# A change to a kernel

A Trainium2 kernel in raw Bass. Each change is traced through the code before it is run; then its result is given, and at the end why.

## The inputs

From the reference program:

~~~python
kernel_name = 'mk_cond_resid_d4_seqx_r4_f9c2e6'
~~~

The reference program's inputs, by name, type and shape:

~~~text
x: float32 [2, 1024, 256]
cond_64: float32 [2, 64]
fside_16xSxS_0: float32 [16, 1024, 1024]
mask_BxS_bf1: bool [2, 1024]
mask_BxS_bk0: bool [2, 1024]
L0_cond_wt: float32 [8, 256]
L0_cond_wg: float32 [8, 64]
L0_cond_w_gate: float32 [8, 256, 128]
L0_cond_w_up: float32 [8, 256, 128]
L0_cond_w_down: float32 [8, 128, 256]
L0_cond_sw_gate: float32 [256, 256]
L0_cond_sw_up: float32 [256, 256]
L0_cond_sw_down: float32 [256, 256]
L1_cond_g_norm: float32 [256]
L1_cond_Wq: float32 [256, 1024]
L1_cond_Wkv: float32 [256, 128]
L1_cond_q_scale: float32 [64]
L1_cond_k_scale: float32 [64]
L1_cond_null_attn_bias: float32 [16]
L1_cond_w0: float32 [1, 256]
L1_cond_b0: float32 [256]
L1_cond_g0: float32 [256]
L1_cond_w1: float32 [256, 256]
L1_cond_b1: float32 [256]
L1_cond_g1: float32 [256]
L1_cond_w2: float32 [256, 16]
L1_cond_b2: float32 [16]
L1_cond_Wout: float32 [1024, 256]
L1_cond_g_out: float32 [256]
L2_cond_g_in: float32 [256]
L2_cond_null_attn_bias: float32 [16]
L2_cond_Wq: float32 [256, 1024]
L2_cond_Wkv: float32 [256, 128]
L2_cond_Wo: float32 [1024, 256]
L2_cond_g_out: float32 [256]
L3_cond_g_norm: float32 [256]
L3_cond_Wq: float32 [256, 1024]
L3_cond_Wkv: float32 [256, 128]
L3_cond_q_scale: float32 [64]
L3_cond_k_scale: float32 [64]
L3_cond_null_attn_bias: float32 [16]
L3_cond_w0: float32 [1, 256]
L3_cond_b0: float32 [256]
L3_cond_g0: float32 [256]
L3_cond_w1: float32 [256, 256]
L3_cond_b1: float32 [256]
L3_cond_g1: float32 [256]
L3_cond_w2: float32 [256, 16]
L3_cond_b2: float32 [16]
L3_cond_Wout: float32 [1024, 256]
L3_cond_g_out: float32 [256]
~~~

## The kernel

This version passes the check below. Parts that the changes do not touch are left out, as marked.

~~~python
from contextlib import ExitStack, contextmanager
from itertools import count
import numpy as np
import concourse.bass as bass
from concourse import mybir
F32 = mybir.dt.float32
FR = mybir.dt.float32r
U8 = mybir.dt.uint8
U32 = mybir.dt.uint32
ALU = mybir.AluOpType
ACT = mybir.ActivationFunctionType
AX = mybir.AxisListType
P = 128
B, S, D = 2, 1024, 256
NT = S // P
NTT = B * NT
KD = D // P
H, DH = 16, 64
NPAIR = H // 2
# ... lines 20 to 22 left out
BANK = 512
BIG = 1e30
EPS = 1e-5
# ... lines 26 to 28 left out
    places, at = [], 0
    for width in widths:
        at = 0 if at + width > 4 * S else at
        places.append(at)
        at += width
    last = []
    for u, width in enumerate(widths):
        before = [n for n in range(u - len(widths), u)
                  if places[n] < places[u] + width and places[u] < places[n] + widths[n]]
# ... lines 38 to 40 left out
BIAS_AT, BIAS_AFTER = bias_places()
# ... lines 42 to 56 left out
    def __init__(self, eng, sem, start=0):
        self.eng, self.sem, self.start, self.n = eng, sem, start, 0
    def step(self, instruction):
        instruction.then_inc(self.sem, 1)
        self.n += 1
    def settle(self):
        self.eng.wait_ge(self.sem, self.start + self.n)
# ... lines 64 to 68 left out
class Place:
    def __init__(self, sems, marks, half, turn, per_half, size, pairs):
        self.sems, self.marks, self.half, self.turn, self.per_half = sems, marks, half, turn, per_half
        self.size, self.pairs = size, pairs
    def wait(self, eng, name, n):
        mark = self.marks[name]
        eng.wait_ge(self.sems[name], self.turn * mark + (self.half * self.per_half * mark + mark + n))
    def wait_loads(self, eng, name, per_turn, n):
        eng.wait_ge(self.sems[name], self.turn * per_turn + (self.half * self.per_half * per_turn + n))
# ... lines 78 to 97 left out
    for half in range(B):
# ... lines 99 to 114 left out
def tensors(nc):
    serial = next(SERIAL)
    with ExitStack() as stack:
        def sb(name, shape, dt=F32):
            return stack.enter_context(nc.sbuf_tensor(f"{name}_{serial}", shape, dt))
        def ps(name, shape, dt=F32):
            return stack.enter_context(nc.psum_tensor(f"{name}_{serial}", shape, dt))
# ... lines 122 to 124 left out
def f32(ap):
    return ap.bitcast(F32)
def three_products(eng, out, left, right, start, stop):
    pairs = ((0, 0), (0, 1), (1, 0))
    for n, (a, b) in enumerate(pairs):
        last = eng.matmul(out, left[a], right[b], start=start and n == 0, stop=stop and n == len(pairs) - 1)
    return last
def moe_route(nc, t, x, wt_t, cond_t, wg_t):
    CH = B * S // BANK
    TPC = NTT // CH
    NTR = 4
    names = ["w_in", "x_tr", "x_hi", "x_lo", "w_hl", "cond_mm", "lt", "lt_copy", "logits", "dve", "exp_in", "exp_out"]
    names += [f"x_in{c}" for c in range(CH)] + ["select_in"]
    with tensors(nc) as (sb, ps):
        ebc = sb("route_ebc", [P, NPAIR + 1, P])
        wt = sb("route_wt", [P, KD, E])
        wt_h, wt_l = (sb(f"route_wt_{n}", [P, KD, P], FR) for n in "hl")
# ... lines 142 to 155 left out
        tr = [ps(f"route_tr{n}", [P, BANK])[:, 0:KD * P] for n in range(NTR)]
# ... lines 157 to 159 left out
        with Phase(nc, t, names) as (block, s):
            @block.sync
            def _(eng):
                eng.dma_start(t["ident"][:], t["in_ident"]).then_inc(s["w_in"], 16)
# ... lines 164 to 209 left out
            def _(eng):
                for n in range(NTT):
                    eng.wait_ge(s["x_tr"], n + 1)
                    eng.activation(t["xt_h"][:, :, n * P:(n + 1) * P],
                                   tr[n % NTR].rearrange("p (k i) -> p k i", k=KD), ACT.Copy).then_inc(s["x_hi"], 1)
# ... lines 215 to 217 left out
                eng.activation(score[:], shifted[:], ACT.Exp).then_inc(s["exp_out"], 1)
            @block.vector
            def _(eng):
# ... lines 221 to 227 left out
                eng.tensor_tensor(wt_l[:, :, 0:E], wt[:], f32(wt_h[:, :, 0:E]), ALU.subtract).then_inc(s["w_hl"], 1)
# ... lines 229 to 231 left out
                def mean_logits(c):
                    eng.wait_ge(s["lt"], c + 1)
                    b = c * BANK // S
                    eng.tensor_scalar(lts[:, c * BANK:(c + 1) * BANK], lt[c % 2][0:E, :], cond_l[:, b:b + 1], 0.5,
                                      ALU.add, ALU.mult).then_inc(s["lt_copy"], 1)
                for n in range(NTT):
                    eng.wait_ge(s["x_hi"], n + 1)
                    eng.tensor_tensor(t["xt_l"][:, :, n * P:(n + 1) * P],
                                      tr[n % NTR].rearrange("p (k i) -> p k i", k=KD),
                                      f32(t["xt_h"][:, :, n * P:(n + 1) * P]), ALU.subtract).then_inc(s["x_lo"], 1)
# ... lines 242 to 252 left out
                eng.tensor_tensor(shifted[:], logits[:], top[:, :, 0:1].to_broadcast([P, NTT, E]),
                                  ALU.subtract).then_inc(s["exp_in"], 1)
# ... lines 255 to 263 left out
                def normalize(eps):
                    own.step(eng.tensor_reduce(total[:], score[:], AX.X, ALU.add))
                    own.settle()
                    if eps:
                        own.step(eng.tensor_scalar(total[:], total[:], eps, None, ALU.add))
                        own.settle()
                    own.step(eng.reciprocal(inv[:], total[:]))
                    own.settle()
# ... lines 272 to 282 left out
def moe_experts(nc, t, w_gate, w_up, w_down):
# ... lines 284 to 291 left out
    with tensors(nc) as (sb, ps):
        raw = sb("moe_raw", [P, PAR, WC])
        wh, wl = (sb(f"moe_w{n}", [P, PAR, WC], FR) for n in "hl")
# ... lines 295 to 297 left out
        hid_h, hid_l = (sb(f"moe_hid_{n}", [P, 2, BANK], FR) for n in "hl")
# ... lines 299 to 307 left out
        with Phase(nc, t, names) as (block, s):
            def load(eng, unit, q):
                one = bass.ds(unit, 1)
                for src, at in ((w_gate, 0), (w_up, KD * M)):
                    eng.dma_start(raw[:, q, at:at + KD * M].rearrange("p (k m) -> p k m", k=KD),
                                  src[one, :, :].rearrange("o (k p) m -> p (o k) m", p=P)).then_inc(s[f"w_in{q}"], 16)
                eng.dma_start(raw[:, q, 2 * KD * M:WC],
                              w_down[one, :, :].rearrange("o p d -> p (o d)")).then_inc(s[f"w_in{q}"], 16)
            @block.sync
            def _(eng):
                with eng.Fori(0, NU // PAR) as it:
                    turn = Turns(s, it, marks)
                    for q in range(PAR):
                        turn.wait(eng, "w_split", q + 1 - PAR)
# ... lines 322 to 325 left out
            def _(eng):
                def gate_up(turn, c):
                    q, tok = c // NC % PAR, c % NC
                    if c % NC == 0:
                        turn.wait(eng, "w_split", c // NC + 1)
# ... lines 331 to 347 left out
                def step(it, c, has):
                    turn = Turns(s, it, marks)
                    if has(c + 1, TURN):
                        gate_up(turn, c + 1)
                    if has(c - 1, TURN):
                        down_of(turn, c - 1)
# ... lines 354 to 356 left out
            def _(eng):
                def step(it, c, has):
                    if not has(c, TURN):
                        return
                    turn = Turns(s, it, marks)
                    turn.wait(eng, "gu", c + 1)
                    turn.wait(eng, "hidden", c - 1)
                    eng.activation(slope[:, c % 2, :], gate[c % 2][:], ACT.Copy, scale=0.01).then_inc(s["slope"], 1)
                    turn.wait(eng, "hidden", c + 1)
                    turn.wait(eng, "down", c - 1)
                    eng.activation(hid_h[:, c % 2, :], hid[:, c % 2, :], ACT.Copy).then_inc(s["hid_hi"], 1)
# ... lines 368 to 370 left out
            def _(eng):
                start(eng, s, marks, "hid_lo")
                with eng.Fori(0, NU // PAR) as it:
                    turn = Turns(s, it, marks)
                    for c in range(TURN):
                        turn.wait(eng, "hid_hi", c + 1)
                        eng.tensor_tensor(hid_l[:, c % 2, :], hid[:, c % 2, :], f32(hid_h[:, c % 2, :]),
                                          ALU.subtract).then_inc(s["hid_lo"], 1)
            @block.vector
            def _(eng):
                def split(turn, it, unit):
# ... lines 382 to 391 left out
                    eng.tensor_tensor(wl[:, q, :], raw[:, q, :], f32(wh[:, q, :]), ALU.subtract
                                      ).then_inc(s["w_split"], 1)
# ... lines 394 to 401 left out
                def add_down(turn, c):
# ... lines 403 to 405 left out
                    for i in range(TPC):
                        n = (c % NC) * TPC + i
                        last = eng.scalar_tensor_tensor(t["x"][:, n, :], down[c % 2][:, i, :], unit_w[:, q, n:n + 1],
                                                        t["x"][:, n, :], ALU.mult, ALU.add)
                    last.then_inc(s["added"], 1)
                def step(it, c, has):
                    turn = Turns(s, it, marks)
                    if has(c, TURN):
                        hidden(turn, c)
                    if has(c - 2, TURN):
                        add_down(turn, c - 2)
                    if c % NC == 2 and has(c // NC + 1, PAR):
                        split(turn, it, c // NC + 1)
                start(eng, s, marks, "w_split", "leaky", "w_hi", "hidden", "added")
                run(eng, step, *RUN)
                eng.wait_ge(s["added"], TURN * (NU // PAR + 1))
# ... lines 422 to 430 stand in the diff
        wx = sb("lw_wx", [P, KD, 2 * P])
        gain = sb("lw_gain", [P, KD])
        k0 = sb("lw_k0", [P, DH])
        k0n = sb("lw_k0n", [P, DH])
# ... lines 435 to 439 left out
        mask8 = sb("lw_mask8", [B, S], U8)
        pen = sb("lw_pen", [B, S])
        pen_r = sb("lw_pen_r", [B, S], FR)
        v0m = t["v0m"]
# ... lines 444 to 464 stand in the diff
                def load(name, dst, src):
                    eng.dma_start(dst, src).then_inc(s[name], 16)
                if normed:
# ... lines 468 to 473 stand in the diff
                    load("rb_in", b2[:], w["b2"].rearrange("(n o) -> n o", o=1))
                load("gain", gain[:], w["g_norm"])
                load("gain", mask8[:], mask)
                for at in (0, DH, VAL):
                    load("gain", wx[:, :, at:at + DH], w["Wkv"][:, at // VAL * DH:(at // VAL + 1) * DH].rearrange(
                        "(k p) n -> p k n", p=P))
                load("gain", k0[:], rows(cond[0, :]))
                for c in range(2):
                    load("gain", v0[c * DH:(c + 1) * DH, :], cond[1, :].rearrange("(d o) -> d o", o=1))
                if normed:
                    load("gain", kscale[:], rows(w["k_scale"]))
                    load("gain", qs[:], rows(w["q_scale"]))
                    for c in range(2):
                        load("gain", t["kscale"][c * DH:(c + 1) * DH, :], w["k_scale"].rearrange("(d o) -> d o", o=1))
                        load("gain", qcol[c * DH:(c + 1) * DH, :], w["q_scale"].rearrange("(d o) -> d o", o=1))
                load("gain", t["null_bias"][:], rows(w["null_attn_bias"]))
                load("gain", t["gain_out"][:], rows(w["g_out"]))
                load("in", wq[:], w["Wq"].rearrange("(k p) n -> p k n", p=P))
                eng.wait_ge(s["pen"], 1)
# ... lines 493 to 502 stand in the diff
                eng.wait_ge(s["in"], n_in)
                eng.wait_ge(s["pen_out"], 16 * B)
            def null_products(eng):
                eng.wait_ge(s["folded"], 1)
                eng.wait_ge(s["k0n"], 1)
                for k in range(KD):
                    last = eng.tensor_tensor(prod[:, k, :].rearrange("p (h d) -> p h d", h=H),
                                             wq[:, k, :].rearrange("p (h d) -> p h d", h=H),
                                             k0n[:].unsqueeze(1).to_broadcast([P, H, DH]), ALU.mult)
                last.then_inc(s["prod"], 1)
            def low_part(eng):
                eng.wait_ge(s["hi"], 1)
                eng.tensor_tensor(t["wq_l"][:], wq[:], f32(t["wq_h"][:]), ALU.subtract).then_inc(s["lo"], 1)
            @block.gpsimd
            def _(eng):
# ... lines 518 to 520 left out
                eng.wait_ge(s["lo"], 1)
            @block.vector
            def _(eng):
                own = Own(eng, s["dve"])
                rb = Own(eng, s["rb_dve"])
                def null_key():
# ... lines 527 to 529 left out
                    eng.tensor_scalar(pen_r[:], pen[:], BIG, -BIG, ALU.mult, ALU.add).then_inc(s["pen"], 1)
# ... lines 531 to 536 left out
                    if not normed:
                        eng.tensor_scalar(k0n[:], k0[:], DH ** -0.5, None, ALU.mult).then_inc(s["k0n"], 1)
# ... lines 539 to 543 left out
                    eng.tensor_reduce(ss[:], k0n[:], AX.X, ALU.add).then_inc(s["norm_in"], 1)
# ... lines 545 to 547 left out
                    own.step(eng.reciprocal(ss[:], ss[:]))
                    own.settle()
                    eng.scalar_tensor_tensor(k0n[:], k0[:], ss[:, 0:1], kscale[:], ALU.mult, ALU.mult
                                             ).then_inc(s["k0n"], 1)
                def null_columns():
                    eng.wait_ge(s["prod"], 1)
                    for k in range(KD):
                        own.step(eng.tensor_reduce(wx[:, k, NUL:NUL + H], prod[:, k, :].rearrange("p (h d) -> p h d", h=H),
                                                   AX.X, ALU.add))
                    own.settle()
                    own.step(eng.tensor_copy(t["wx_h"][:], wx[:]))
# ... lines 559 to 609 stand in the diff
                own.step(eng.memset(v0m[:], 0.0))
                own.step(eng.memset(wx[:, :, NUL + H:], 0.0))
                if not normed:
                    null_key()
                    null_products(eng)
# ... lines 615 to 632 stand in the diff
            def _(eng):
                def fold():
                    if normed:
                        eng.wait_ge(s["norm_in"], 1)
                        eng.activation(ss[:], ss[:], ACT.Sqrt).then_inc(s["norm"], 1)
                    eng.wait_ge(s["gain"], n_small)
                    eng.wait_ge(s["in"], n_in)
                    for k in range(KD):
                        last = eng.activation(wq[:, k, :], wq[:, k, :], ACT.Copy, scale=gain[:, k:k + 1])
                    last.then_inc(s["folded"], 1)
                    eng.wait_ge(s["folded"], 1)
                    eng.activation(t["wq_h"][:], wq[:], ACT.Copy).then_inc(s["hi"], 1)
                if not normed:
# ... lines 646 to 698 stand in the diff
    NCH = NTT // CT
    ORDER = (0, 2, 4, 6, 1, 3, 5, 7)
    ITEMS = 2 + NPAIR
    KEY, VALUE = 0, 1
    N = NCH * ITEMS
# ... lines 704 to 706 left out
    FIRST = HEAD_SLOTS if bias is None else BIAS_IN_FLIGHT
    names = ["dve", "var", "std", "xn", "xtr", "xt_hi", "xt_lo", "main", "sq", "ss", "norm", "inv", "inv_t",
             "r", "used", "k_hi", "k_lo", "q_hi", "q_lo_p", "q_lo_d", "vt", "v_tr", "v_out", "nul", "null"]
    names += [f"store{n}" for n in range(NST)] + ["first"]
    with tensors(nc) as (sb, ps):
        stats = sb("pj_stats", [P, NTT, 6])
        mv = sb("pj_mv", [P, NTT, 2])
        rstd = sb("pj_rstd", [P, NTT])
        xb = sb("pj_xb", [P, CT, D])
        xth, xtl = (sb(f"pj_xt{n}", [P, 2, KD, BANK], FR) for n in "hl")
        qh, ql = (sb(f"pj_q{n}", [P, NST, BANK], FR) for n in "hl")
# ... lines 718 to 738 left out
        def chunk(g, off, first=0):
# ... lines 740 to 756 left out
        with Phase(nc, t, names) as (block, s):
# ... lines 758 to 768 left out
            def _(eng):
                for q in range(NCH * NPAIR):
                    b, cols = place(q // NPAIR)
                    eng.wait_ge(s["q_hi"], q + 1)
                    eng.dma_start(t["q_dram"][b * NPAIR + pair(q), 0, :, cols], f32(qh[:, q % NST, :])).then_inc(s[f"store{q % NST}"], 16)
                    low_done(eng, s, q)
                    eng.dma_start(t["q_dram"][b * NPAIR + pair(q), 1, :, cols], f32(ql[:, q % NST, :])).then_inc(s[f"store{q % NST}"], 16)
# ... lines 776 to 788 left out
            def _(eng):
# ... lines 790 to 817 left out
                def sums(c, second):
                    eng.wait_ge(s["sq"], c * (ITEMS - 1) + (ITEMS - 1 if second else ITEMS // 2))
# ... lines 820 to 832 left out
                def spread(g):
                    c, i, q = item(g)
                    if i == VALUE:
                        return
                    r = r_number(c, i)
                    eng.wait_ge(s["inv"], c + 1)
                    if r >= 2:
                        eng.wait_ge(s["used"], r - 1)
                    which = NPAIR if i == KEY else pair(q)
                    eng.matmul(rps[r % 2][:], t["ebc"][:, which, :], inv_hl[:, c % 2, :], start=True, stop=True
                               ).then_inc(s["r"], 1)
# ... lines 844 to 862 left out
            def _(eng):
                def copy(out, in_, **scale):
                    return eng.activation(out, in_, ACT.Copy, **scale)
                def deviation(c):
                    eng.wait_ge(s["var"], c + 1)
                    at = slice(c * CT, (c + 1) * CT)
                    eng.activation(rstd[:, at], rstd[:, at], ACT.Sqrt).then_inc(s["std"], 1)
# ... lines 870 to 896 left out
                def key_high(c):
                    b, cols = place(c)
# ... lines 899 to 902 left out
                    else:
                        eng.wait_ge(s["main"], c * ITEMS + KEY + 1)
                        copy(out, mps[(c * ITEMS + KEY) % NMP][:], scale=DH ** -0.5).then_inc(s["k_hi"], 1)
# ... lines 906 to 918 left out
                def norms(c):
                    eng.wait_ge(s["ss"], 2 * c + 2)
                    eng.wait_ge(s["inv"], c)
                    eng.activation(nrm[:], ssp[:], ACT.Sqrt).then_inc(s["norm"], 1)
# ... lines 923 to 948 left out
            def _(eng):
                own = Own(eng, s["dve"])
                def statistics(c):
# ... lines 952 to 958 left out
                    eng.tensor_scalar(rstd[:, c * CT:(c + 1) * CT], mv[:, c * CT:(c + 1) * CT, 1], EPS, None, ALU.add
                                      ).then_inc(s["var"], 1)
                def standardize(c):
                    at = slice(c * CT, (c + 1) * CT)
                    eng.wait_ge(s["std"], c + 1)
# ... lines 964 to 1019 left out
                def key_low(c):
                    b, cols = place(c)
                    eng.wait_ge(s["k_hi"], c + 1)
                    out, high = t["k_lp"][0:DH, b, cols], f32(t["k_hh"][0:DH, b, cols])
                    if normed:
                        eng.tensor_tensor(out, kn[0:DH, :], high, ALU.subtract).then_inc(s["k_lo"], 1)
                    else:
                        eng.scalar_tensor_tensor(out, mps[(c * ITEMS + KEY) % NMP][0:DH, :], DH ** -0.5, high,
                                                 ALU.mult, ALU.subtract).then_inc(s["k_lo"], 1)
                def query_norms(c, i, q):
# ... lines 1030 to 1033 left out
                    eng.tensor_tensor(qn[:, q % NQN, :], qs[:, q % NQS, :], rps[r % 2][:], ALU.mult).then_inc(s["used"], 1)
                def query_low(c, i, q):
# ... lines 1036 to 1038 left out
                    eng.tensor_tensor(ql[:, q % NST, :], from_, f32(qh[:, q % NST, :]), ALU.subtract).then_inc(s["q_lo_d"], 1)
# ... lines 1040 to 1081 left out
def load_queries(eng, t, sem, g, pair):
    cols = slice((g % 2) * BANK, (g % 2 + 1) * BANK)
# ... lines 1084 to 1089 left out
        eng.dma_start(t["bias"][:, n * S:(n + 1) * S], t["bands"][one, :, :].rearrange("o p c -> p (o c)")).then_inc(sem, 16)
# ... lines 1091 to 1095 left out
def load_outputs(eng, t, sem, c):
    cols = slice((c % 2) * BANK, (c % 2 + 1) * BANK)
    pairs = slice(c // 2 * NPAIR, (c // 2 + 1) * NPAIR)
    eng.dma_start(t["o_in"][:, c % 2, :, :], t["o_dram"][pairs, :, cols].rearrange("a p i -> p a i")).then_inc(sem, 16)
def attend(nc, t, w, bias):
    HP = 2
    U = HP * NT * 2
# ... lines 1103 to 1106 left out
    NTR = 3
# ... lines 1108 to 1126 left out
    def weights_at(g, j):
        full = 4 * (g % 2)
# ... lines 1129 to 1132 left out
    with tensors(nc) as (sb, ps):
# ... lines 1134 to 1161 left out
        with Phase(nc, t, names) as (block, s):
# ... lines 1163 to 1165 left out
            def _(eng):
                def store(place, g):
                    place.wait(eng, "out", g + 1)
                    one = bass.ds(place.turn * HP + (place.half * NPAIR + g // 2), 1)
                    cols = slice((g % 2) * BANK, (g % 2 + 1) * BANK)
# ... lines 1171 to 1227 left out
            def _(eng):
# ... lines 1229 to 1243 left out
                def transposes(turn, u):
                    turn.wait(eng, ("norm_d", "norm_p")[u % 2], u // 2 + 1)
                    for m in range(first(u), first(u + 1)):
                        old = m - NTR
                        turn.wait(eng, ("ev_a", "ev_d")[old % 2], old // 2 + 1)
                        at, blocks = pieces[m % NPC]
                        for c in range(blocks):
                            here = ZERO + (at + c) * P
                            last = eng.transpose(t_ps[m % NTR][:, c * P:(c + 1) * P], row[:, u % RING, here:here + P],
                                                 t["ident"][:])
                        last.then_inc(s["tr"], 1)
# ... lines 1255 to 1270 left out
                def step(turn, n, has):
                    u = n - 2
                    if has(u, U):
                        transposes(turn, u)
                    if has(n + 3, U):
                        logits(turn, n + 3)
                    g = u // GU - 1
                    if u % GU in VALUES_AT and has(g, NGRP):
                        values(turn, g, VALUES_AT.index(u % GU))
# ... lines 1280 to 1282 left out
            def _(eng):
                start(eng, s, marks, "biased", "inv", "norm_d", "ev_d")
                def inverse(turn, u):
                    turn.wait(eng, "exp", u + 2)
                    two = slice(u % RING, u % RING + 2)
                    eng.reciprocal(inv[:, two], rsum[:, two]).then_inc(s["inv"], 1)
# ... lines 1289 to 1292 left out
                def add_bias(turn, u):
                    p, tile, side, width = unit(u)
                    turn.wait(eng, "null_in", u // 2 + 1)
                    turn.wait(eng, "tr", first(u - RING + 1))
                    turn.wait(eng, "qk", u + 1)
                    slot = (2 * p + side if toeplitz else u) % NBIAS
                    lo = (2 * p + side + 1) * S - width if toeplitz else BIAS_AT[u % U]
                    if not toeplitz:
                        turn.wait(eng, "diag", u + 1)
                    elif tile == 0:
                        turn.wait_loads(eng, f"bias{slot}", 16, 16 * (u // U + 1))
# ... lines 1304 to 1308 left out
                def step(turn, n, has):
                    if n % 2 == 1 and has(n, U):
                        inverse(turn, n - 1)
                    if has(n - 3, U):
                        evacuate(eng, turn, n - 3, eng.tensor_copy, 1, "ev_d")
                    if n % 2 == 1 and has(n, U):
                        normalize_even(turn, n - 1)
                    if has(n + 2, U):
                        add_bias(turn, n + 2)
# ... lines 1318 to 1339 left out
                def step(turn, n, has):
                    if has(n - 3, U):
                        evacuate(eng, turn, n - 3, copy, 0, "ev_a")
                    if has(n + 1, U):
                        exponent(turn, n + 1)
                    g = (n - 7) // GU - 1
                    if (n - 7) % GU == 0 and has(g, NGRP):
                        output(turn, g)
                    if turn.known() and 0 <= turn.turn < TURNS and turn.half < B - 1 and n % 6 == 0 and 12 <= n < 36:
                        out_weights(n // 6 - 2)
# ... lines 1350 to 1353 left out
            def _(eng):
                def mask_corner(turn, u):
                    p, tile, side, width = unit(u)
                    slot = u % NBIAS
                    turn.wait_loads(eng, f"bias{slot}", 16 * U // NBIAS, 16 * (u // NBIAS + 1))
                    eng.sem_inc(s["gate"], 1)
                    lo = BIAS_AT[u % U] + tile * P
# ... lines 1361 to 1385 left out
                def step(turn, n, has):
                    if not toeplitz and has(n + 4, U):
                        mask_corner(turn, n + 4)
                    if turn.known() and 0 <= turn.turn < TURNS and turn.half < B - 1 and n % 6 == 2 and 14 <= n < 38:
                        low_weights(n // 6 - 2)
                    if n % 2 == 0:
                        return
                    if has(n - 1, U):
                        normalize_odd(turn, n)
                        null_weights(turn, n - 1)
                    if has(n + 5, U):
                        null_logits(turn, n + 5)
# ... lines 1398 to 1401 left out
def close_layer(nc, t, out):
# ... lines 1403 to 1407 left out
    with tensors(nc) as (sb, ps):
        oh, ol = (sb(f"cl_o{n}", [P, SLOTS, NPAIR, P], FR) for n in "hl")
# ... lines 1410 to 1412 left out
        stats = sb("cl_stats", [P, NTT, 6])
        mv = sb("cl_mv", [P, NTT, 2])
        rstd = sb("cl_rstd", [P, NTT])
# ... lines 1416 to 1418 left out
        with Phase(nc, t, names) as (block, s):
# ... lines 1420 to 1444 left out
            def _(eng):
                def std(c):
                    at = slice(c * CT, (c + 1) * CT)
                    eng.wait_ge(s["var"], c + 1)
                    eng.activation(rstd[:, at], rstd[:, at], ACT.Sqrt).then_inc(s["std"], 1)
                def high(n):
# ... lines 1451 to 1455 left out
                    eng.activation(oh[:, n % SLOTS, :, :], o(n), ACT.Copy).then_inc(s["o_hi"], 1)
                def y_copy(n):
# ... lines 1458 to 1460 left out
                    eng.activation(y_of(n), yps[n % 2][:, 0:D], ACT.Copy).then_inc(s["y_copy"], 1)
# ... lines 1462 to 1464 left out
                eng.activation(null_out[:], vps[:, 0:D], ACT.Copy).then_inc(s["null_in"], 1)
                for n in range(NTT):
# ... lines 1467 to 1469 left out
                    eng.activation(nwt[:, n % 2, :], nps[n % 2][:, 0:P], ACT.Copy).then_inc(s["n_copy"], 1)
# ... lines 1471 to 1477 left out
            def _(eng):
# ... lines 1479 to 1482 left out
                for n in range(NTT):
                    if n >= 2:
                        eng.wait_ge(s["n_copy"], n - 1)
                    eng.transpose(nps[n % 2][:, 0:P], t["null_w"][:, n, :], t["ident"][:]).then_inc(s["n_tr"], 1)
# ... lines 1487 to 1498 left out
            def _(eng):
                own = Own(eng, s["dve"])
                def low(n):
# ... lines 1502 to 1509 left out
                def variances(c):
                    at = slice(c * CT, (c + 1) * CT)
                    own.settle()
                    eng.tensor_scalar(rstd[:, at], mv[:, at, 1], EPS, None, ALU.add).then_inc(s["var"], 1)
                def close(c):
                    at = slice(c * CT, (c + 1) * CT)
                    eng.wait_ge(s["std"], c + 1)
# ... lines 1517 to 1520 left out
                    last.then_inc(s["normal"], 1)
                    if c == NCH - 1:
                        eng.wait_ge(s["normal"], c + 1)
                        eng.wait_ge(s["added"], c)
                        half = y[:, c % 2, :, :]
                        own.step(eng.tensor_tensor(half, half, t["gain_out"][:].unsqueeze(1).to_broadcast([P, CT, D]), ALU.mult))
                        own.settle()
                        eng.tensor_tensor(t["x"][:, at, :], t["x"][:, at, :], half, ALU.add).then_inc(s["added"], 1)
# ... lines 1529 to 1544 left out
            def _(eng):
                for c in range(NCH - 1):
                    at = slice(c * CT, (c + 1) * CT)
                    half = y[:, c % 2, :, :]
                    eng.wait_ge(s["normal"], c + 1)
# ... lines 1550 to 1552 left out
                    eng.tensor_tensor(t["x"][:, at, :], t["x"][:, at, :], half, ALU.add).then_inc(s["added"], 1)
def program(nc, a, out):
# ... lines 1555 to 1557 left out
    with ExitStack() as stack, tensors(nc) as (sb, _):
# ... lines 1559 to 1565 left out
        t["ident"] = sb("ident", [P, P])
# ... lines 1567 to 1570 left out
        t["dist"] = sb("dist", [P, NT])
# ... lines 1572 to 1577 left out
        for layer, normed in ((1, True), (2, False), (3, True)):
# ... lines 1579 to 1583 left out
            bias = None if normed else a["fside"]
# ... lines 1585 to 1612 left out
def kernel(**inputs):
# ... lines 1614 to 1629 left out
    of, at, col = _np.arange(P) // DH, _np.arange(P) // 32, _np.arange(P) % 32
# ... lines 1631 to 1635 left out
         _np.broadcast_to(0.5 * one_row[None, None, :32], (P, 1, 32))], 1).astype(_np.float32)
    arrays["ebc"] = _np.concatenate(
        [rows_of[:, :, None] & (col[:, None, None] % 4 == 2 * (pairs[None, :, None] % 2) + of[None, None, :]),
         _np.broadcast_to(one_row[:, None, None], (P, 1, P))], 1).astype(_np.float32)
    arrays["low_rows"] = -(((col >= 4) & (col < 8)) | (one_row & (col == 9))).astype(_np.float32)[:, None]
# ... lines 1641 to 1647 stand in the diff
    aps = {n[3:]: nc.dram_tensor(n, v.shape, _mybir.dt.from_np(v.dtype), kind="ExternalInput").ap()
           for n, v in arrays.items()}
    out = nc.dram_tensor("out", (B, S, D), F32, kind="ExternalOutput").ap()
    program(nc, aps, out)
    result = _run(nc, [arrays], core_ids=[0])
    return result.results[0]["out"]
~~~

## The check

Each version is built for the chip and then run in the instruction-level simulator with its race detector on. The run must end, and the outputs must be finite and agree with the reference within bounds. A version can fail by a data race, a semaphore race, a deadlock, NaN or inf, wrong values, a read of memory that it has not written, or a refusal by the build. The simulator fills memory that was never written with NaN and refuses most reads of bytes that still belong to an earlier tile. The race detector takes semaphore waits and drains, with what follows from them, as order. Queue order serves between TensorE's matmuls and transposes, except in the row-tile case below; on another engine it does not order a compute instruction's write after an earlier compute instruction's read, whatever the distance. It also counts as data races, when nothing orders them, two engines on one PSUM bank and 32-partition quadrant, reads included; two matmuls from different row tiles of one tiling mode into one bank and quadrant; and two Pool instructions in which different Q7 cores both read or both write the same 16 partitions, the cores being counted from each operand's start partition. A wait on an engine's compute instruction covers its earlier compute instructions. Most reads of SBUF or PSUM bytes last written under another tensor's name are refused, padding included.

## Change 1, to the kernel above

~~~diff
--- before.py
+++ after.py
@@ -422,9 +422,8 @@
 def prepare_layer(nc, t, w, cond, mask, normed):
     names = ["in", "gain", "dve", "norm_in", "norm", "v0_in", "folded", "k0n", "prod", "hi", "lo"]
     names += ["pen", "pen_out"]
-    names += ["rb_in", "rb_dve", "act_in", "act_out", "tr", "tr_free", "tr_hi", "mm", "silu", "out"]
+    names += ["rb_in", "rb_dve", "var", "std", "offset", "normal", "tr", "tanh", "silu", "high", "low", "mm", "w_split", "half", "out"]
     NS, HALF = 2, NT // 2
-    HALVES = range(NT // HALF)
     with tensors(nc) as (sb, ps):
         wq = sb("lw_wq", [P, KD, H * DH])
         prod = sb("lw_prod", [P, KD, H * DH])
@@ -444,21 +443,28 @@
         n_small, n_in = 16 * (10 + 6 * normed), 16
         VAL, NUL = 2 * DH, 3 * DH
         if normed:
-            vec = {n: sb(f"rb_{n}", [P, D]) for n in ("w0", "b0", "g0", "b1", "g1")}
+            vec = {n: sb(f"rb_{n}", [P, D]) for n in ("w0", "b0", "b1")}
+            g = [sb(f"rb_g{n}", [P, KD]) for n in range(NS)]
             w1 = sb("rb_w1", [P, KD, D])
             w1h, w1l = (sb(f"rb_w1{n}", [P, KD, D], FR) for n in "hl")
             w2 = sb("rb_w2", [P, KD, P])
             w2h, w2l = (sb(f"rb_w2{n}", [P, KD, P], FR) for n in "hl")
             b2 = sb("rb_b2", [H, 1])
             h = sb("rb_h", [P, NT, D])
-            e = sb("rb_e", [P, NT, D])
+            z = sb("rb_z", [P, NT, D])
             stats = sb("rb_stats", [P, NT, 6])
             mv = sb("rb_mv", [P, NT, 2])
-            rstd = sb("rb_rstd", [P, NT])
-            hth, htl = (sb(f"rb_ht{n}", [P, KD, S], FR) for n in "hl")
+            rstd, off = (sb(f"rb_{n}", [P, NT]) for n in ("rstd", "off"))
+            half_g = sb("rb_half_g", [P, NS, KD])
+            th, u = (sb(f"rb_{n}", [P, KD, S]) for n in ("th", "u"))
+            uh, ul = (sb(f"rb_u{n}", [P, KD, S], FR) for n in "hl")
             brow = sb("rb_brow", [H, BROW])
-            tr = [ps(f"rb_tr{n}", [P, BANK])[:, 0:KD * P] for n in range(2)]
+            tr = [ps(f"rb_tr{n}", [P, KD, BANK]) for n in range(NT // HALF)]
             mm = ps("rb_mm", [P, NT, D])
+        def tiles(i):
+            return slice(i * HALF, (i + 1) * HALF)
+        def cols(m):
+            return slice(m % 2 * BANK, (m % 2 + 1) * BANK)
         with Phase(nc, t, names) as (block, s):
             @block.sync
             def _(eng):
@@ -468,6 +474,8 @@
                     load("rb_in", t["dist"][:], t["in_dist"])
                     for n in vec:
                         load("rb_in", vec[n][:], rows(w[n]))
+                    for n in range(NS):
+                        load("rb_in", g[n][:], w[f"g{n}"])
                     load("rb_in", w1[:], w["w1"].rearrange("(k p) n -> p k n", p=P))
                     eng.wait_ge(s["rb_dve"], 1)
                     load("rb_in", w2[:, :, 0:H], w["w2"].rearrange("(k p) n -> p k n", p=P))
@@ -493,10 +501,9 @@
                 for b in range(B):
                     load("pen_out", f32(t["k_lp"][DH:DH + 1, b, :]), f32(pen_r[b:b + 1, :]))
                 if normed:
-                    eng.wait_ge(s["rb_in"], 16 * 9)
                     eng.wait_ge(s["out"], 1)
                     load("rb_in", t["brow"], brow[:])
-                    eng.wait_ge(s["rb_in"], 16 * 10)
+                    eng.wait_ge(s["rb_in"], 16 * 11)
                     eng.dma_start(t["bands"], bass.AP(t["brow"].tensor, P - 1, [[BROW, H], [-1, P], [1, S]])
                                   ).then_inc(t["bands_sem"], 16)
                 eng.wait_ge(s["gain"], n_small)
@@ -559,51 +566,56 @@
                     own.settle()
                     own.step(eng.tensor_tensor(t["wx_l"][:], wx[:], f32(t["wx_h"][:]), ALU.subtract))
                     own.settle()
-                def spread(x):
-                    return x[:].unsqueeze(1).to_broadcast([P, HALF, D])
-                def distance_layer(layer):
-                    def tiles(i):
-                        return range(i * HALF, (i + 1) * HALF)
-                    def half(x, i):
-                        return x[:, i * HALF:(i + 1) * HALF]
-                    for i in HALVES:
-                        if layer:
-                            eng.wait_ge(s["mm"], i + 1)
-                            rb.step(eng.tensor_tensor(half(h, i), half(mm, i), spread(vec["b1"]), ALU.add))
-                        else:
-                            for n in tiles(i):
-                                rb.step(eng.scalar_tensor_tensor(h[:, n, :], vec["w0"][:], t["dist"][:, n:n + 1],
-                                                                 vec["b0"][:], ALU.mult, ALU.add))
-                        rb.settle()
-                        for n in tiles(i):
-                            rb.step(eng.bn_stats(stats[:, n, :], h[:, n, :]))
-                        rb.settle()
-                        for n in tiles(i):
-                            rb.step(eng.bn_aggr(mv[:, n, :], stats[:, n, :]))
-                        rb.settle()
-                        eng.tensor_scalar(half(rstd, i), mv[:, i * HALF:(i + 1) * HALF, 1], EPS, None, ALU.add
-                                          ).then_inc(s["act_in"], 1)
-                    for i in HALVES:
-                        eng.wait_ge(s["act_out"], 4 * layer + i + 1)
-                        rb.step(eng.reciprocal(half(rstd, i), half(rstd, i)))
-                        rb.settle()
-                        for n in tiles(i):
-                            rb.step(eng.tensor_scalar(h[:, n, :], h[:, n, :], mv[:, n, 0:1], rstd[:, n:n + 1],
-                                                      ALU.subtract, ALU.mult))
-                        rb.settle()
-                        eng.tensor_tensor(half(h, i), half(h, i), spread(vec[f"g{layer}"]), ALU.mult
-                                          ).then_inc(s["act_in"], 1)
-                    for i in HALVES:
-                        eng.wait_ge(s["act_out"], 4 * layer + i + 3)
-                        rb.step(eng.tensor_scalar(half(e, i), half(e, i), 1.0, None, ALU.add))
-                        rb.settle()
-                        rb.step(eng.reciprocal(half(e, i), half(e, i)))
-                        rb.settle()
-                        eng.tensor_tensor(half(h, i), half(h, i), half(e, i), ALU.mult).then_inc(s["silu"], 1)
-                    for n in range(NT):
-                        eng.wait_ge(s["tr_hi"], NT * layer + n + 1)
-                        eng.tensor_tensor(htl[:, :, n * P:(n + 1) * P], tr[n % 2].rearrange("p (k i) -> p k i", k=KD),
-                                          f32(hth[:, :, n * P:(n + 1) * P]), ALU.subtract).then_inc(s["tr_free"], 1)
+                def distances(i):
+                    for n in range(i * HALF, (i + 1) * HALF):
+                        last = eng.scalar_tensor_tensor(h[:, n, :], vec["w0"][:], t["dist"][:, n:n + 1], vec["b0"][:],
+                                                        ALU.mult, ALU.add)
+                    rb.step(last)
+                def add_first_bias(i):
+                    eng.wait_ge(s["mm"], i + 1)
+                    rb.step(eng.tensor_tensor(h[:, tiles(i), :], mm[:, tiles(i), :],
+                                              vec["b1"][:].unsqueeze(1).to_broadcast([P, HALF, D]), ALU.add))
+                def variances(m):
+                    at = tiles(m % 2)
+                    rb.settle()
+                    for n in range(at.start, at.stop):
+                        last = eng.bn_stats(stats[:, n, :], h[:, n, :])
+                    rb.step(last)
+                    rb.settle()
+                    for n in range(at.start, at.stop):
+                        last = eng.bn_aggr(mv[:, n, :], stats[:, n, :])
+                    rb.step(last)
+                    rb.settle()
+                    eng.tensor_scalar(rstd[:, at], mv[:, at, 1], EPS, None, ALU.add).then_inc(s["var"], 1)
+                def offsets(m):
+                    at = tiles(m % 2)
+                    eng.wait_ge(s["std"], m + 1)
+                    rb.step(eng.reciprocal(rstd[:, at], rstd[:, at]))
+                    rb.settle()
+                    eng.scalar_tensor_tensor(off[:, at], mv[:, at, 0], -1.0, rstd[:, at], ALU.mult, ALU.mult
+                                             ).then_inc(s["offset"], 1)
+                def silu(m):
+                    for kk in range(KD):
+                        eng.wait_ge(s["tanh"], KD * m + kk + 1)
+                        eng.scalar_tensor_tensor(u[:, kk, cols(m)], th[:, kk, cols(m)], 1.0, tr[m % 2][:, kk, :],
+                                                 ALU.add, ALU.mult).then_inc(s["silu"], 1)
+                def low_silu(m):
+                    for kk in range(KD):
+                        eng.wait_ge(s["high"], KD * m + kk + 1)
+                        eng.tensor_tensor(ul[:, kk, cols(m)], u[:, kk, cols(m)], f32(uh[:, kk, cols(m)]), ALU.subtract
+                                          ).then_inc(s["low"], 1)
+                def split_weights():
+                    for layer, x in ((0, w1), (1, w2)):
+                        for kk in range(KD):
+                            last = eng.tensor_scalar(x[:, kk, :], x[:, kk, :], g[layer][:, kk:kk + 1], 0.5, ALU.mult, ALU.mult)
+                    rb.step(last)
+                    rb.settle()
+                    for full, hi in ((w1, w1h), (w2, w2h)):
+                        last = eng.tensor_copy(hi[:], full[:])
+                    rb.step(last)
+                    rb.settle()
+                    for full, hi, lo in ((w1, w1h, w1l), (w2, w2h, w2l)):
+                        eng.tensor_tensor(lo[:], full[:], f32(hi[:]), ALU.subtract).then_inc(s["w_split"], 1)
                 if normed:
                     rb.step(eng.memset(w2[:], 0.0))
                     rb.step(eng.memset(brow[:], -BIG))
@@ -615,18 +627,29 @@
                     low_part(eng)
                     null_columns()
                     return
-                eng.wait_ge(s["rb_in"], 16 * 9)
+                eng.wait_ge(s["rb_in"], 16 * 10)
                 rb.settle()
-                for full, hi in ((w1, w1h), (w2, w2h)):
-                    rb.step(eng.tensor_copy(hi[:], full[:]))
-                rb.settle()
-                for full, hi, lo in ((w1, w1h, w1l), (w2, w2h, w2l)):
-                    rb.step(eng.tensor_tensor(lo[:], full[:], f32(hi[:]), ALU.subtract))
-                distance_layer(0)
+                distances(0)
+                variances(0)
+                distances(1)
+                variances(1)
+                offsets(0)
+                offsets(1)
+                split_weights()
+                silu(0)
+                low_silu(0)
                 null_key()
-                distance_layer(1)
+                silu(1)
+                low_silu(1)
+                for i in range(2):
+                    add_first_bias(i)
+                    variances(2 + i)
+                    offsets(2 + i)
                 null_columns()
-                eng.wait_ge(s["mm"], len(HALVES) + 1)
+                for i in range(2):
+                    silu(2 + i)
+                    low_silu(2 + i)
+                eng.wait_ge(s["mm"], 3)
                 eng.tensor_scalar(brow[:, 0:S], mm[0:H, 0:S // D, :].rearrange("p a b -> p (a b)"), b2[:], None, ALU.add
                                   ).then_inc(s["out"], 1)
             @block.scalar
@@ -646,53 +669,90 @@
                     fold()
                     eng.wait_ge(s["hi"], 1)
                     return
-                for layer in range(NS):
-                    for i in HALVES:
-                        at = slice(i * HALF, (i + 1) * HALF)
-                        eng.wait_ge(s["act_in"], 4 * layer + i + 1)
-                        eng.activation(rstd[:, at], rstd[:, at], ACT.Sqrt).then_inc(s["act_out"], 1)
-                    for i in HALVES:
-                        at = slice(i * HALF, (i + 1) * HALF)
-                        eng.wait_ge(s["act_in"], 4 * layer + i + 3)
-                        eng.activation(e[:, at, :], h[:, at, :], ACT.Exp, scale=-1.0).then_inc(s["act_out"], 1)
-                    for n in range(NT):
-                        if layer and n % HALF == 0:
-                            eng.wait_ge(s["mm"], n // HALF + 1)
-                        eng.wait_ge(s["tr"], NT * layer + n + 1)
-                        eng.activation(hth[:, :, n * P:(n + 1) * P], tr[n % 2].rearrange("p (k i) -> p k i", k=KD),
-                                       ACT.Copy).then_inc(s["tr_hi"], 1)
-                    if layer == 0:
-                        fold()
+                def deviation(m):
+                    eng.wait_ge(s["var"], m + 1)
+                    eng.activation(rstd[:, tiles(m % 2)], rstd[:, tiles(m % 2)], ACT.Sqrt).then_inc(s["std"], 1)
+                def normalize(m):
+                    at = tiles(m % 2)
+                    eng.wait_ge(s["offset"], m + 1)
+                    if m >= 2:
+                        eng.wait_ge(s["tr"], m - 1)
+                    for n in range(at.start, at.stop):
+                        last = eng.activation(z[:, n, :], h[:, n, :], ACT.Identity, scale=rstd[:, n:n + 1], bias=off[:, n:n + 1])
+                    last.then_inc(s["normal"], 1)
+                def tangent(m):
+                    eng.wait_ge(s["tr"], m + 1)
+                    if m == 0:
+                        eng.wait_ge(s["rb_in"], 16 * 10)
+                    if m >= 2:
+                        eng.wait_ge(s["silu"], KD * (m - 1))
+                    for kk in range(KD):
+                        eng.activation(th[:, kk, cols(m)], tr[m % 2][:, kk, :], ACT.Tanh, scale=half_g[:, m // 2, kk:kk + 1]
+                                       ).then_inc(s["tanh"], 1)
+                def high_silu(m):
+                    if m >= 2:
+                        eng.wait_ge(s["mm"], m - 1)
+                    for kk in range(KD):
+                        eng.wait_ge(s["silu"], KD * m + kk + 1)
+                        eng.activation(uh[:, kk, cols(m)], u[:, kk, cols(m)], ACT.Copy).then_inc(s["high"], 1)
+                eng.wait_ge(s["rb_in"], 16 * 10)
+                for n in range(NS):
+                    last = eng.activation(half_g[:, n, :], g[n][:], ACT.Copy, scale=0.5)
+                last.then_inc(s["half"], 1)
+                eng.wait_ge(s["half"], 1)
+                deviation(0)
+                deviation(1)
+                normalize(0)
+                normalize(1)
+                tangent(0)
+                high_silu(0)
+                tangent(1)
+                high_silu(1)
+                fold()
+                deviation(2)
+                deviation(3)
+                normalize(2)
+                normalize(3)
+                tangent(2)
+                high_silu(2)
+                tangent(3)
+                high_silu(3)
             @block.tensor
             def _(eng):
                 if not normed:
                     return
-                for layer in range(NS):
-                    for n in range(NT):
-                        if n % HALF == 0:
-                            eng.wait_ge(s["silu"], len(HALVES) * layer + n // HALF + 1)
-                        if NT * layer + n >= 2:
-                            eng.wait_ge(s["tr_free"], NT * layer + n - 1)
-                        for k in range(KD):
-                            last = eng.transpose(tr[n % 2][:, k * P:(k + 1) * P], h[:, n, k * P:(k + 1) * P],
-                                                 t["ident"][:])
-                        last.then_inc(s["tr"], 1)
-                    if layer == 0:
-                        for i in HALVES:
-                            eng.wait_ge(s["tr_free"], HALF * (i + 1))
-                            for n in range(i * HALF, (i + 1) * HALF):
-                                for k in range(KD):
-                                    last = three_products(
-                                        eng, mm[:, n, :], [x[:, k, n * P:(n + 1) * P] for x in (hth, htl)],
-                                        [x[:, k, :] for x in (w1h, w1l)], k == 0, k == KD - 1)
-                            last.then_inc(s["mm"], 1)
-                eng.wait_ge(s["tr_free"], NT * NS)
+                def transposes(m):
+                    eng.wait_ge(s["normal"], m + 1)
+                    if m >= 2:
+                        eng.wait_ge(s["silu"], KD * (m - 1))
+                    for kk in range(KD):
+                        for n in range(HALF):
+                            last = eng.transpose(tr[m % 2][:, kk, n * P:(n + 1) * P],
+                                                 z[:, m % 2 * HALF + n, kk * P:(kk + 1) * P], t["ident"][:])
+                    last.then_inc(s["tr"], 1)
+                def second(m):
+                    eng.wait_ge(s["w_split"], 1)
+                    eng.wait_ge(s["low"], KD * (m + 1))
+                    for n in range(m * HALF, (m + 1) * HALF):
+                        for kk in range(KD):
+                            last = three_products(eng, mm[:, n, :], [x[:, kk, n * P:(n + 1) * P] for x in (uh, ul)],
+                                                  [x[:, kk, :] for x in (w1h, w1l)], kk == 0, kk == KD - 1)
+                    last.then_inc(s["mm"], 1)
+                transposes(0)
+                transposes(1)
+                second(0)
+                second(1)
+                transposes(2)
+                transposes(3)
+                eng.wait_ge(s["w_split"], 2)
+                eng.wait_ge(s["var"], 4)
                 for c in range(S // BANK):
-                    for k in range(KD):
+                    eng.wait_ge(s["low"], KD * (3 + c))
+                    for kk in range(KD):
                         last = three_products(
                             eng, mm[:, 2 * c:2 * c + 2, :].rearrange("p a b -> p (a b)"),
-                            [x[:, k, :] for x in (w2h, w2l)],
-                            [x[:, k, c * BANK:(c + 1) * BANK] for x in (hth, htl)], k == 0, k == KD - 1)
+                            [x[:, kk, :] for x in (w2h, w2l)],
+                            [x[:, kk, c * BANK:(c + 1) * BANK] for x in (uh, ul)], kk == 0, kk == KD - 1)
                 last.then_inc(s["mm"], 1)
 def project(nc, t, normed, bias):
     CT = 4
@@ -1641,7 +1701,7 @@
     for layer, names in WEIGHTS.items():
         for n in names:
             arrays[f"L{layer}_{n}"] = raw[f"L{layer}_cond_{n}"]
-            if n in ("g_norm", "g_in"):
+            if n in ("g_norm", "g_in", "g0", "g1"):
                 arrays[f"L{layer}_{n}"] = arrays[f"L{layer}_{n}"].reshape(KD, P).T
     arrays = {f"in_{n}": _np.ascontiguousarray(v) for n, v in arrays.items()}
     nc = _bacc.Bacc("TRN2", target_bir_lowering=False, num_devices=1)
~~~

### Trace

1. Hunks in order.
   - Names: `act_in`, `act_out`, `tr_free`, `tr_hi` go; `var`, `std`, `offset`, `normal`, `tanh`, `high`, `low`, `w_split`, `half` come; `HALVES` goes.
   - Tensors: `vec` shrinks from five to three; `g` (two `[P, KD]`), `z`, `off`, `half_g`, `th`, `u`, `uh`, `ul` are new; `e`, `hth`, `htl` go; `tr` becomes two `[P, KD, BANK]`.
   - Sync loads: two loads of `g[n]` on `rb_in`.
   - Sync tail: the wait for `16 * 9` goes; the last wait becomes `16 * 11`.
   - Vector functions: rewritten around transposed SiLU with tanh; weights folded with `g` and 0.5.
   - Vector order: opens with `rb_in >= 16 * 10`, then the new sequence.
   - Scalar: `deviation`, `normalize`, `tangent`, `high_silu`; waits on `rb_in >= 16 * 10`.
   - Tensor: `transposes`, `second`, and the w2 product.
   - Host: `g0`, `g1` reshaped to `[P, KD]`.

2. PSUM. `tr` is 2 tensors of 2*512*4 = 4096 bytes, two banks each, so four banks. `mm` is 8*256*4 = 8192 bytes, four banks. The sum is eight, the whole of PSUM. A transpose piece `tr[m % 2][:, kk, n*P:(n+1)*P]` stays in one bank. This fits on the printed allocations.

3. SBUF. `th` and `u` add 8 KiB each; `uh`, `ul` replace `hth`, `htl`; `z` replaces `e`; two 1 KiB vectors leave. The total cannot be formed from the printed lines, and growth is about 14 KiB. Nothing here shows a refusal.

4. Loads on `rb_in`. Does the old constant agree with the old loads? Old: `dist` 1, `vec` 5, `w1` 1, `w2` 1, `b2` 1, which is 9. The vector queue waited for `16 * 9`. Then `load("rb_in", t["brow"], brow[:])` made ten, and the sync queue waited for `16 * 10`. Both constants agree exactly.

5. The same count afterwards: `dist` 1, `vec` 3 (`w0`, `b0`, `b1`), `g` 2 (`for n in range(NS)`, NS = 2), `w1` 1, `w2` 1, `b2` 1. The sum is again 9, so 144. Two entries left `vec` and two loads came in, a net change of zero. The new waits ask for 160 before any `brow` store.

6. Could a tenth increment come from elsewhere? The only other printed `rb_in` increment is the `brow` load, behind `eng.wait_ge(s["out"], 1)`. The signal `out` comes from the last vector instruction on `brow`, and the vector queue stands at `eng.wait_ge(s["rb_in"], 16 * 10)` long before it. An unprinted increment is not indicated, because the old constants 9 and 10 close on the printed loads.

7. Walk of the engines in layer 1, normed.
   - Sync issues `dist`, three `vec`, two `g`, `w1`: `rb_in` reaches 112. It waits for `rb_dve >= 1`, which the vector `memset` of `w2` gives before the vector wait. Then `w2` and `b2`: 144. It continues with the `gain` and `in` loads, then stands at `s["pen"] >= 1`.
   - Vector does its four memsets and stands at 160 with the semaphore at 144. `pen` is produced in `null_key()`, which comes after that wait.
   - Scalar stands at its own `16 * 10` before `half_g`.
   - Tensor stands at `normal >= 1`, which scalar gives.
   - No queue can raise `rb_in` past 144. Even with `brow` stored the total would be 160, below the last wait of `16 * 11` = 176.

8. Remaining places: order of the two layers. Does `distances` order all four tiles with one `rb.step(last)`? A wait on an engine's compute instruction covers its earlier compute instructions, so `rb.settle()` in `variances` covers them. `add_first_bias(0)` overwrites `h` tiles 0 to 3 after `mm >= 1`; that requires `low >= 2`, hence `silu`, hence `tanh`, `tr` and `normal`, so scalar has read those tiles. That closes.

9. `z` reuse: `normalize(2)` waits `tr >= 1`, so transposes of `z` tiles 0 to 3 are complete. `tr[0]` reuse: `transposes(2)` waits `silu >= 2`, and each `silu` waited for its tanh, so both readers are done. `tangent(2)` waits `silu >= 2` before rewriting `th[:, :, 0:512]`. `high_silu(2)` waits `mm >= 1` before rewriting `uh`; the vector's `low_silu(2)` waits `high >= 5`, which follows that. All these close.

10. PSUM conflict between the tanh read and the silu read of `tr[m % 2][:, kk, :]`. The tanh of kk = 0 and kk = 1 are in different banks; silu on kk waits `tanh >= 2m + kk + 1`. ScalarE may then read bank kk = 1 while VectorE reads bank kk = 0. No shared bank is met at once.

11. The w2 product writes `mm[:, 2c:2c+2, :]`, bank c, after `var >= 4`, which comes after both `add_first_bias` reads. The final `mm >= 3` covers both c by TensorE order. The 0.5 and `g` fold gives 0.5*g*z*(1+tanh(0.5*g*z)), the SiLU of g*z, with the same `(k p)` layout from the host's `reshape(KD, P).T`. The arithmetic closes.

12. Weighing. The dataflow of the new sequence holds up where printed. The count in steps 4 to 7 does not: three queues stop on a semaphore that cannot exceed 144 while 160 is asked, on every schedule, before the first normed distance value. No access that could race, and no wrong value, is reached first. The forecast is a hang in the first layer.

Verdict before the run: it deadlocks (chance of passing: 3 in 100).

### Result

The version deadlocked.

~~~text
DeadlockException: Deadlock detected!
simulate(): machine quiescent with 39 timeline(s) still parked — deadlock:
  core 0 I-1386: parked on SemWait { wait: SyncWait { sync_type: semaphore, id: 112, ant_name: Some("phase11"), wait_mode: sem_ge_imm, wait_value: Some(1), wait_reg: None }, receive_overhead_ns: 0 }
  core 0 I-1398: parked on SemWait { wait: SyncWait { sync_type: semaphore, id: 107, ant_name: Some("phase6"), wait_mode: sem_ge_imm, wait_value: Some(1), wait_reg: None }, receive_overhead_ns: 8 }
  core 0 I-1411: parked on SemWait { wait: SyncWait { sync_type: semaphore, id: 114, ant_name: Some("phase13"), wait_mode: sem_ge_imm, wait_value: Some(160), wait_reg: None }, receive_overhead_ns: 11 }
  core 0 I-1562: parked on SemWait { wait: SyncWait { sync_type: semaphore, id: 114, ant_name: Some("phase13"), wait_mode: sem_ge_imm, wait_value: Some(160), wait_reg: None }, receive_overhead_ns: 8 }
  core 0 I-1639: parked on SemWait { wait: SyncWait { sync_type: semaphore, id: 119, ant_name: Some("phase18"), wait_mode: sem_ge_imm, wait_value: Some(1), wait_reg: None }, receive_overhead_ns: 29 }
[cut]
~~~

## Trying a fix

Steps 5 to 7 found it: `phase13` is `rb_in`; I-1411 and I-1562 want 160 of 144, leaving `pen`, `folded` and `normal` parked; output is cut. The count must match everywhere. Likely behind it: `null_key` needs `fold`, which follows `high_silu(1)`, which needs the later `silu(1)`.

~~~diff
--- before.py
+++ after.py
@@ -504,5 +504,5 @@
                     eng.wait_ge(s["out"], 1)
                     load("rb_in", t["brow"], brow[:])
-                    eng.wait_ge(s["rb_in"], 16 * 11)
+                    eng.wait_ge(s["rb_in"], 16 * 10)
                     eng.dma_start(t["bands"], bass.AP(t["brow"].tensor, P - 1, [[BROW, H], [-1, P], [1, S]])
                                   ).then_inc(t["bands_sem"], 16)
@@ -628,5 +628,5 @@
                     null_columns()
                     return
-                eng.wait_ge(s["rb_in"], 16 * 10)
+                eng.wait_ge(s["rb_in"], 16 * 9)
                 rb.settle()
                 distances(0)
@@ -639,7 +639,7 @@
                 silu(0)
                 low_silu(0)
-                null_key()
                 silu(1)
                 low_silu(1)
+                null_key()
                 for i in range(2):
                     add_first_bias(i)
@@ -684,5 +684,5 @@
                     eng.wait_ge(s["tr"], m + 1)
                     if m == 0:
-                        eng.wait_ge(s["rb_in"], 16 * 10)
+                        eng.wait_ge(s["rb_in"], 16 * 9)
                     if m >= 2:
                         eng.wait_ge(s["silu"], KD * (m - 1))
@@ -696,5 +696,5 @@
                         eng.wait_ge(s["silu"], KD * m + kk + 1)
                         eng.activation(uh[:, kk, cols(m)], u[:, kk, cols(m)], ACT.Copy).then_inc(s["high"], 1)
-                eng.wait_ge(s["rb_in"], 16 * 10)
+                eng.wait_ge(s["rb_in"], 16 * 9)
                 for n in range(NS):
                     last = eng.activation(half_g[:, n, :], g[n][:], ACT.Copy, scale=0.5)
~~~

Nine loads give 144 for the vector and scalar waits, and the `brow` store makes 160 for sync. That store follows `out`, hence both earlier waits. With `null_key` after `low_silu(1)`, scalar reaches `fold` before vector needs `norm`, and `norm_in` still precedes `add_first_bias`. Tile reuse closes through `mm`, `silu` and `tr`. PSUM is full at eight banks, but the version did build. An unprinted wait or a numeric bound remains the main risk. Chance of passing: 85 in 100.

The patched version passed the check.

The run confirms the restored counts and the move of `null_key()` together; neither of the two was run alone, so no run shows that the move was needed, and the patched version was not run on a chip. The patch cures the fault and keeps the tanh form of SiLU. It gives up `null_key()` between the two halves of the first SiLU. That the cycle passes through `norm` was a guess at left-out lines, marked likely.

## Why change 1 failed

The deciding rule comes from the code: a `wait_ge` above every reachable value never ends. A chip would hang too, as the Trainium skill's page on debugging hangs lists unsatisfiable semaphore waits. Before the change, nine loads met `16 * 9` and `brow` made the tenth.

The second fault, likely since the wait on `norm` is left out, rests on another rule: two queues that each wait for a later signal of the other never move. Before the change, `null_key()` and `fold()` both stood after layer 0, so neither waited on the other's later work.

The trace in hindsight. The forecast was right, by the right cause; steps 4 to 7 decided it.

Step 12, "three queues stop on a semaphore that cannot exceed 144 while 160 is asked", is false: two do, vector and scalar. Sync stands at `pen` and tensor at `normal`, as step 7 itself says.

Step 12, "The dataflow of the new sequence holds up where printed", is doubtful: `null_key()` before `silu(1)` against `high_silu(1)` before `fold()` closes a likely cycle through `norm` and `silu >= 3`. Steps 8 to 11 never tested that order. The patched version has `null_key()` after `low_silu(1)`.

The build produced a program that ran, which settles the space doubt of step 3.

To carry over. When loads move between lists that share one semaphore, recount every increment against every wait value. When a sequence is reordered on two engines, line up both orders at each handshake, here `null_key()` with `fold()`, even after one deadlock is found.
